# Finishing the last row: PSUM accumulators, Vector adds and turn-back waits for the final blocks

A Trainium2 kernel in raw Bass, reviewed for correctness before it was run.

## The reference

~~~python
import numpy as np
import jax
import jax.numpy as jnp
def _softmax(x, axis=-1):
    return jax.nn.softmax(x, axis=axis)
def _gelu(x):
    return jax.nn.gelu(x, approximate=True)
def _silu(x):
    return jax.nn.silu(x)
def _sigmoid(x):
    return jax.nn.sigmoid(x)
def _layernorm(x, axis=-1, eps=1e-05):
    m = jnp.mean(x, axis=axis, keepdims=True)
    v = jnp.var(x, axis=axis, keepdims=True)
    return (x - m) / jnp.sqrt(v + eps)
def _scatter_add(tgt, idx, src, axis=0):
    return tgt.at[idx].add(src)
def _segment_sum(src, seg, n):
    return jax.ops.segment_sum(src, seg, n)
kernel_name = 'mk_adj_resnorm_d1_adj_r2_6f2131'
def setup_inputs(seed: int=0):
    np.random.seed(seed)
    _w = jnp.asarray
    def _rec_inputs():
        import jax
        import jax.numpy as jnp
        _gk = jax.random.key(seed)
        x = 0.5 + 0.2887 * jax.random.normal(jax.random.fold_in(_gk, 1), (4096, 256), jnp.float32)
        _a = jax.random.bernoulli(jax.random.fold_in(_gk, 2), 0.00195312, (4096, 4096))
        _a = jnp.logical_or(_a, jnp.eye(4096, dtype=bool))
        _af = _a.astype(jnp.float32)
        _af = _af * jax.random.uniform(jax.random.fold_in(_gk, 3), (4096, 4096), jnp.float32, 0.05, 1)
        adj = _af
        return (x, adj)
    x, adj = _rec_inputs()
    def _L0_gnn_setup():
        import jax, jax.numpy as jnp
        import numpy as np
        N = 4096
        IN_C = 256
        OUT_C = 256
        key = jax.random.key(seed)
        k1, k2, k3 = jax.random.split(key, 3)
        adj_matrix = jax.random.uniform(k1, (N, N), dtype=jnp.float32)
        x = jax.random.uniform(k2, (N, IN_C), dtype=jnp.float32)
        weight = jax.random.uniform(k3, (IN_C, OUT_C), dtype=jnp.float32) / 4 - 0.125
        return {'x': x, 'adj_matrix': adj_matrix, 'weight': weight}
    _L0_gnn_all = _L0_gnn_setup()
    _L0_gnn_in = {k: v for k, v in _L0_gnn_all.items() if k in ('weight',)}
    del _L0_gnn_all
    return {'x': x, 'adj': adj, 'L0_gnn_weight': _L0_gnn_in['weight']}
def reference(x, adj, L0_gnn_weight):
    import jax
    import jax.numpy as jnp
    def _L0_gnn_ref(x, adj_matrix, weight):
        import jax, jax.numpy as jnp
        import numpy as np
        N = 4096
        IN_C = 256
        OUT_C = 256
        n = adj_matrix.shape[0]
        deg = jnp.sum(adj_matrix, axis=1)
        dinv = (deg + 1.0) ** (-0.5)
        aug = dinv[:, None] * (adj_matrix + jnp.eye(n, dtype=adj_matrix.dtype)) * dinv[None, :]
        return jax.nn.relu(aug @ x @ weight)
    x = _layernorm(x + _L0_gnn_ref(x, adj, L0_gnn_weight), axis=-1)
    return x
_drawn_inputs = setup_inputs
def setup_inputs(seed=0):
    import zlib
    import numpy as np
    out = dict(_drawn_inputs(seed))
    spreads = {}
    factors = {}
    for name, (base, spread) in spreads.items():
        noise = np.random.default_rng([zlib.crc32(name.encode()), seed]).standard_normal(out[name].shape)
        drawn = base * np.exp(spread * noise) if base else spread * noise
        out[name] = jnp.asarray(drawn.astype(out[name].dtype))
    for name, factor in factors.items():
        out[name] = (out[name] * factor).astype(out[name].dtype)
    return out
~~~

## The kernel before

This version failed with a data race:

~~~text
PsumBankConflict: PSUM bank conflict (core 0): DVE READ(z00) and the earlier PE WRITE(z00) both use PSUM bank 0, partitions 0-31, and nothing orders them: the earlier instruction is PE instruction #1691 and engine DVE is only synchronized with PE instructions through #1688. Two engines may not access one 2048-byte PSUM bank within the same 32-partition quadrant at the same time, reads included and whether or not their bytes overlap (here partitions 0-127 on PE and 0-127 on DVE): the bank is one single-ported RAM per partition and the hardware does not arbitrate. On trn2 the NEFF runs to completion and NRT reports TRAINIUM_NC_ERROR_TYPE_PSUM_COLLISION (NRT_EXEC_COMPLETED_WITH_ERR, code 1004), a colliding read can return corrupted data and a colliding Activation or DVE write is mostly dropped; measured for every pairing of a PE write, an Activation read or write and a DVE read or write in one block, clean across quadrants and across banks. Order the two with a semaphore wait, or put them on different banks. (neuron-cc's scheduler fences such pairs, in a pass concourse does not run; Tile serializes the accesses to each PSUM bank.)
Prior Instruction I-4162 :  PE Matmult out=[dt.float32@z00_set+256:[[512, 128], [1, 256]]] in=[dt.float32r@hi_set+256:[[4096, 128], [1, 256]], dt.float32r@y_set+12544:[[16384, 128], [1, 128]]] start_tensor_calc=False stop_tensor_calc=False tile_size=(128, 128) tile_position=(0, 0) 
[cut]
~~~

~~~python
import concourse.bass as bass
from concourse import mybir
from contextlib import ExitStack
P = 128
N = 4096
C = 256
CT = C // P
R = 512
T = R // P
B = N // R
BLK = T * R
HALF = BLK // 2
EPS = 1e-5
RAW_SLOTS = 4
SPLIT_SLOTS = 2
NAT_SLOTS = 3
XT_SLOTS = 2
X_SLOTS = 5
EARLY = 3
def low(k):
    return max(k + 1, 2)
def start(k):
    return sum(low(r) for r in range(k))
def upper(k):
    return sum(B - low(r) for r in range(k))
STREAM1 = [(0, 0), (1, 0), (2, 0), (0, 1), (1, 1), (2, 1), (3, 0), (2, 2),
           (3, 1), (3, 2), (4, 0), (3, 3), (4, 1), (4, 2), (4, 3), (5, 0), (4, 4)]
STREAM1 += [(k, j) for k in range(B) for j in range(low(k)) if (k, j) not in STREAM1]
AHEAD = [3, 7, 11, 16]
def place(k, j):
    return STREAM1.index((k, j))
BY_VECTOR = [1, 3, 5, upper(1) + 1, upper(1) + 3, upper(1) + 5, upper(2) + 4]
PHASE1 = start(B)
TOTAL = B * B
ORDER = [3, 6, 2, 5, 1, 4, 0]
def schedule():
    rows = [(k, [(place(k, j), j) for j in range(low(k))]) for k in range(B)]
    n = PHASE1
    for k in ORDER:
        rows.append((k, [(n + i, low(k) + i) for i in range(B - low(k))]))
        n += B - low(k)
    return rows
def nat_turns(k):
    left, slots = B - 1 - k, k - 1 if k > EARLY else k + 1
    turns = [left // slots + (i < left % slots) for i in range(slots)]
    return turns + [0] * (k + 1 - slots)
def build(nc, at, nat, xt, w, x, out):
    f32 = mybir.dt.float32
    f32r = mybir.dt.float32r
    ALU = mybir.AluOpType
    ACT = mybir.ActivationFunctionType
    AX = mybir.AxisListType
    ctx = ExitStack()
    with ctx:
        def sb(name, shape, dt=f32):
            return ctx.enter_context(nc.sbuf_tensor(name, shape, dt))
        def bank(name):
            return ctx.enter_context(nc.psum_tensor(name, [P, 512], f32))
        def sem(name):
            return ctx.enter_context(nc.semaphore(name))
        raw = sb("raw", [P, RAW_SLOTS * BLK])
        hi = sb("hi", [P, SPLIT_SLOTS * BLK], f32r)
        lo = sb("lo", [P, SPLIT_SLOTS * BLK], f32r)
        hi_f = hi[:, :].bitcast(f32)
        natx = sb("natx", [P, NAT_SLOTS * BLK])
        y = sb("y", [P, N // P, 2, C], f32r)
        y_f = y[:, :, :, :].bitcast(f32)
        xw = sb("xw", [P, N // P, C])
        colsum = sb("colsum", [P, BLK])
        folded = sb("folded", [P, R])
        xts = sb("xts", [P, XT_SLOTS, CT, R])
        ws = sb("ws", [P, CT, C])
        ones = sb("ones", [P, 1])
        ident = sb("ident", [P, P])
        natsum = sb("natsum", [P, B, T, B])
        natdeg = sb("natdeg", [P, T])
        deg = sb("deg", [P, T])
        root = sb("root", [P, 2, T])
        inv = sb("inv", [P, T])
        tmp = sb("tmp", [P, T])
        dinv = sb("dinv", [P, N // P])
        stats = sb("stats", [P, 2, T, 6])
        moments = sb("moments", [P, 2, T, 2])
        var = sb("var", [P, 2, T])
        rstd = sb("rstd", [P, T])
        zmain = [[bank(f"z{s}{c}") for c in range(CT)] for s in range(2)]
        side = [bank(f"side{h}") for h in range(2)]
        deg_bank = bank("degsum")
        w_loaded = sem("w_loaded")
        xt_loaded = [sem(f"xt_loaded{s}") for s in range(XT_SLOTS)]
        raw_loaded = [sem(f"raw_loaded{s}") for s in range(RAW_SLOTS)]
        nat_loaded = [sem(f"nat_loaded{s}") for s in range(NAT_SLOTS)]
        x_loaded = [sem(f"x_loaded{s}") for s in range(X_SLOTS)]
        stored = [sem(f"stored{s}") for s in range(X_SLOTS)]
        raw_ready = sem("raw_ready")
        ident_zero = sem("ident_zero")
        ident_ready = sem("ident_ready")
        consts = sem("consts")
        xw_done = sem("xw_done")
        xw_copied = sem("xw_copied")
        diag_ready = sem("diag_ready")
        hi_ready = sem("hi_ready")
        lo_ready = sem("lo_ready")
        halves_used = sem("halves_used")
        summed = sem("summed")
        fold_done = sem("fold_done")
        nat_summed = sem("nat_summed")
        nat_summed_v = sem("nat_summed_v")
        deg_summed = sem("deg_summed")
        var_ready = sem("var_ready")
        root_ready = sem("root_ready")
        dinv_ready = sem("dinv_ready")
        yhi_ready = sem("yhi_ready")
        y_ready = sem("y_ready")
        z_copied = sem("z_copied")
        z_added = sem("z_added")
        turned = sem("turned")
        relu_done = sem("relu_done")
        normed = sem("normed")
        step = sem("step")
        DIAG = [place(k, k) for k in range(B)]
        ROWS = schedule()
        FINISH = [B - 1] + ORDER
        HALVES = [(0, T // 2), (T // 2, T)]
        LAST = [ROWS[B - 1 + e][1][-1][0] for e in range(B)]
        SUMMED = {place(k, j): start(k) - k + max(j, 1) for k in range(B) for j in range(low(k))}
        def raw_at(n, a=0, size=BLK):
            return raw[:, bass.ds((n % RAW_SLOTS) * BLK + a, size)]
        def split_at(tensor, n, a=0, size=BLK):
            return tensor[:, bass.ds((n % SPLIT_SLOTS) * BLK + a, size)]
        def zbanks(g):
            return side if g == 2 else zmain[g % 2]
        def zt(k):
            return xw[:, k * T:(k + 1) * T, :].rearrange("p t c -> p (t c)").rearrange(
                "p (c r) -> p c r", c=CT)
        def xslot(e):
            s = e % X_SLOTS
            return natx[:, s * T * C:(s + 1) * T * C].rearrange("p (t c) -> p t c", c=C)
        def relu_slot(e):
            return xts[:, e % XT_SLOTS, :, :].rearrange("p c r -> p (c r)").rearrange(
                "p (t c) -> p t c", c=C)
        def sweep(eng, start, stop, body):
            if stop - start >= 3:
                with eng.Fori(start, stop) as n:
                    body(n)
            else:
                for n in range(start, stop):
                    body(n)
        block = ctx.enter_context(nc.Block())
        @block.sync
        def _(sp):
            sp.dma_start(ws[:, :, :], w).then_inc(w_loaded, 16)
            def load_xt(b):
                if b >= XT_SLOTS:
                    sp.wait_ge(xw_done, 2 * (b - XT_SLOTS) + 2)
                sp.dma_start(xts[:, b % XT_SLOTS, :, :], xt[b]).then_inc(xt_loaded[b % XT_SLOTS], 16)
            def load_raw(n):
                if n >= RAW_SLOTS:
                    sp.wait_ge(lo_ready, 2 * (n - RAW_SLOTS) + 2)
                    if n - RAW_SLOTS <= DIAG[4]:
                        sp.wait_ge(summed, SUMMED[n - RAW_SLOTS])
                sp.dma_start(raw_at(n), at[n]).then_inc(raw_loaded[n % RAW_SLOTS], 16)
            def load_nat(m):
                if m >= NAT_SLOTS:
                    former = m - NAT_SLOTS
                    vector = sum(v <= former for v in BY_VECTOR)
                    if former in BY_VECTOR:
                        sp.wait_ge(nat_summed_v, vector)
                    else:
                        sp.wait_ge(nat_summed, former - vector + 1)
                s = m % NAT_SLOTS
                sp.dma_start(natx[:, s * BLK:(s + 1) * BLK], nat[m]).then_inc(nat_loaded[s], 16)
            def load_nats(k, first, stop):
                for i in range(first, stop):
                    load_nat(upper(k) + i)
            load_xt(0)
            load_xt(1)
            load_raw(0)
            load_raw(3)
            for i in range(B - low(0)):
                load_nat(i)
                if i + 2 < B - 2:
                    load_xt(i + 2)
            load_raw(1)
            load_xt(6)
            load_raw(2)
            load_xt(7)
            load_raw(4)
            load_nats(1, 0, 6)
            load_raw(5)
            load_nats(2, 0, 3)
            load_raw(7)
            load_raw(6)
            load_nats(2, 3, 5)
            load_raw(8)
            load_nats(3, 0, 1)
            load_raw(9)
            load_nats(3, 1, 2)
            load_raw(11)
            load_nats(3, 2, 3)
            load_raw(10)
            load_nats(3, 3, 4)
            load_raw(12)
            load_nats(4, 0, 1)
            load_raw(13)
            load_nats(4, 1, 2)
            load_raw(14)
            load_nats(4, 2, 3)
            load_raw(16)
            load_raw(15)
            for k in range(5, B):
                i = 0
                for j, turns in enumerate(nat_turns(k)):
                    if place(k, j) > DIAG[4]:
                        load_raw(place(k, j))
                    load_nats(k, i, i + turns)
                    i += turns
            sp.wait_ge(nat_summed, upper(B) - len(BY_VECTOR))
            def load_x(e):
                if e >= X_SLOTS:
                    sp.wait_ge(stored[e % X_SLOTS], 16 * (e // X_SLOTS))
                sp.dma_start(xslot(e), x[FINISH[e]]).then_inc(x_loaded[e % X_SLOTS], 16)
            def store(e):
                for a, b in [(0, T)] if e < B - 1 else HALVES:
                    sp.wait_ge(normed, T * e + b)
                    sp.dma_start(out[FINISH[e]][:, a:b, :], xslot(e)[:, a:b, :]).then_inc(stored[e % X_SLOTS], 16)
            for e in range(X_SLOTS):
                load_x(e)
            n = PHASE1
            for e in range(B):
                stop = min(TOTAL, LAST[e] + RAW_SLOTS + 5)
                for i in range(n, stop):
                    load_raw(i)
                n = max(n, stop)
                store(e)
                if e + X_SLOTS < B:
                    load_x(e + X_SLOTS)
            for s in range(X_SLOTS):
                sp.wait_ge(stored[s], 16 * (len(range(s, B, X_SLOTS)) + (s == (B - 1) % X_SLOTS)))
        @block.gpsimd
        def _(pool):
            nc.gpsimd.memset(ident[:, :], 0.0).then_inc(ident_zero, 1)
            pool.wait_ge(ident_zero, 1)
            nc.gpsimd.affine_select(out=ident[:, :], in_=ident[:, :], compare_op=ALU.not_equal, fill=1.0,
                                    base=0, pattern=[[-1, P]], channel_multiplier=1).then_inc(ident_ready, 1)
            with pool.Fori(0, TOTAL // RAW_SLOTS) as i:
                for s in range(RAW_SLOTS):
                    pool.wait_ge(raw_loaded[s], 16 * (i + 1))
                    pool.sem_inc(raw_ready, 1)
        @block.scalar
        def _(act):
            def round_hi(n):
                act.wait_ge(raw_ready, n + 1)
                for h in range(2):
                    if not isinstance(n, int) or n >= SPLIT_SLOTS:
                        act.wait_ge(halves_used, 2 * (n - SPLIT_SLOTS) + h + 1)
                    nc.scalar.activation(split_at(hi, n, h * HALF, HALF), raw_at(n, h * HALF, HALF),
                                         ACT.Copy).then_inc(hi_ready, 1)
            def round_diag(k):
                act.wait_ge(diag_ready, k + 1)
                round_hi(DIAG[k])
            def sum_nat(k, i):
                m = upper(k) + i
                s = m % NAT_SLOTS
                act.wait_ge(nat_loaded[s], 16 * (m // NAT_SLOTS + 1))
                if m == 0:
                    act.wait_ge(consts, 1)
                for t in range(T):
                    a = natx[:, s * BLK + t * R:s * BLK + (t + 1) * R]
                    last = nc.scalar.activation(a, a, ACT.Copy, accum_out=natsum[:, k, t, i:i + 1])
                last.then_inc(nat_summed, 1)
            def copy_xw(b):
                for h in range(2):
                    act.wait_ge(xw_done, 2 * b + h + 1)
                    nc.scalar.activation(xw[:, b * T + 2 * h:b * T + 2 * h + 2, :], side[h][:, :],
                                         ACT.Copy).then_inc(xw_copied, 1)
            def take_root(i, src, a=0, b=T):
                act.wait_ge(var_ready, i + 1)
                nc.scalar.activation(root[:, i % 2, a:b], src[:, a:b], ACT.Sqrt).then_inc(root_ready, 1)
            def hi_of_y(k):
                act.wait_ge(dinv_ready, k + 1)
                for t in range(k * T, (k + 1) * T):
                    nc.scalar.activation(y[:, t, 0, :], xw[:, t, :], ACT.Copy,
                                         scale=dinv[:, t:t + 1]).then_inc(yhi_ready, 1)
            def round_y(k):
                take_root(k, deg[:, :])
                hi_of_y(k)
            def copy_z(k):
                act.wait_ge(halves_used, 2 * place(k, low(k) - 1) + 2)
                act.wait_ge(y_ready, k + 1)
                for c in range(CT):
                    last = nc.scalar.activation(zt(k)[:, c, :], zbanks(k)[c][:, :], ACT.Copy)
                last.then_inc(z_copied, 1)
            def relu(e, a=0, b=T):
                k = FINISH[e]
                if e >= XT_SLOTS:
                    act.wait_ge(var_ready, B + e - XT_SLOTS + 1)
                for t in range(a, b):
                    act.wait_ge(turned, T * e + t // 2 * 2 + 2)
                    nc.scalar.activation(relu_slot(e)[:, t, :], side[t // 2][:, t % 2 * C:(t % 2 + 1) * C],
                                         ACT.Relu, scale=dinv[:, k * T + t:k * T + t + 1]).then_inc(relu_done, 1)
            act.wait_ge(consts, 1)
            nc.scalar.activation(root[:, 0, 0:1], ones[:, :], ACT.Sqrt)
            copy_xw(0)
            copy_xw(1)
            sum_nat(0, 0)
            copy_xw(2)
            round_diag(0)
            copy_xw(3)
            sum_nat(0, 2)
            copy_xw(4)
            sum_nat(0, 4)
            copy_xw(5)
            round_y(0)
            round_hi(1)
            sum_nat(1, 0)
            copy_xw(6)
            round_hi(2)
            sum_nat(1, 2)
            copy_xw(7)
            sum_nat(1, 4)
            round_hi(3)
            round_y(1)
            round_diag(1)
            sum_nat(2, 0)
            sum_nat(2, 1)
            round_hi(5)
            copy_z(0)
            round_hi(6)
            copy_z(1)
            sum_nat(2, 2)
            sum_nat(2, 3)
            round_diag(2)
            round_y(2)
            sum_nat(3, 0)
            round_hi(8)
            sum_nat(3, 1)
            round_hi(9)
            copy_z(2)
            sum_nat(3, 2)
            round_hi(10)
            sum_nat(3, 3)
            round_y(3)
            round_diag(3)
            sum_nat(4, 0)
            round_hi(12)
            round_hi(13)
            copy_z(3)
            sum_nat(4, 1)
            round_hi(14)
            sum_nat(4, 2)
            round_hi(15)
            round_y(4)
            round_diag(4)
            for k in range(5, B):
                n0 = start(k)
                i = 0
                first = 0
                for j, turns in enumerate(nat_turns(k)[:k]):
                    if turns or j < 2:
                        if place(k, j) > DIAG[4]:
                            round_hi(place(k, j))
                        first = j + 1
                    if j == 1:
                        copy_z(k - 1)
                    for _ in range(turns):
                        sum_nat(k, i)
                        i += 1
                sweep(act, n0 + first, n0 + k, round_hi)
                round_y(k)
                round_diag(k)
            n = PHASE1
            for busy in sorted({PHASE1, *(n + 2 for n in LAST[:-1]), *(n + 4 for n in LAST[:-1])}):
                sweep(act, n, busy + 1, round_hi)
                n = busy + 1
                if busy == PHASE1:
                    copy_z(B - 1)
                for e in range(B - 1):
                    if busy == LAST[e] + 4:
                        take_root(B + e, var[:, e % 2, :])
                    if busy == LAST[e] + 2:
                        relu(e)
            sweep(act, n, TOTAL, round_hi)
            for h, (a, b) in enumerate(HALVES):
                relu(B - 1, a, b)
                take_root(2 * B - 1 + h, var[:, (B - 1) % 2, :], a, b)
        @block.vector
        def _(dve):
            chain = [0]
            def link(instruction):
                chain[0] += 1
                instruction.then_inc(step, 1)
                dve.wait_ge(step, chain[0])
            nc.vector.memset(ones[:, :], 1.0)
            nc.vector.memset(natsum[:, :, :, :], 0.0).then_inc(consts, 1)
            def wait_block(n):
                if isinstance(n, int) and n in AHEAD:
                    dve.wait_ge(raw_loaded[n % RAW_SLOTS], 16 * (n // RAW_SLOTS + 1))
                else:
                    dve.wait_ge(raw_ready, n + 1)
            def add_identity(k):
                n = DIAG[k]
                wait_block(n)
                if k == 0:
                    dve.wait_ge(ident_ready, 1)
                s = n % RAW_SLOTS * BLK
                a = raw[:, s:s + (T - 1) * (R + P)].rearrange("p (u c) -> p u c", u=T - 1)[:, :, 0:P]
                b = raw[:, s + (T - 1) * (R + P):s + BLK]
                nc.vector.tensor_tensor(a, a, ident[:, :].unsqueeze(1).broadcast_to([P, T - 1, P]), ALU.add)
                nc.vector.tensor_tensor(b, b, ident[:, :], ALU.add).then_inc(diag_ready, 1)
                dve.wait_ge(diag_ready, k + 1)
            def sum_first(k):
                if k < 2:
                    add_identity(k)
                if k:
                    dve.wait_ge(fold_done, k)
                wait_block(place(k, 1))
                nc.vector.tensor_tensor(colsum[:, :], raw_at(place(k, 0)), raw_at(place(k, 1)),
                                        ALU.add).then_inc(summed, 1)
            def sum_next(n, former):
                wait_block(n)
                dve.wait_ge(summed, former)
                nc.vector.tensor_tensor(colsum[:, :], colsum[:, :], raw_at(n), ALU.add).then_inc(summed, 1)
            def sum_nat(k, i):
                m = upper(k) + i
                s = m % NAT_SLOTS
                dve.wait_ge(nat_loaded[s], 16 * (m // NAT_SLOTS + 1))
                nc.vector.tensor_reduce(natsum[:, k, :, i],
                                        natx[:, s * BLK:(s + 1) * BLK].rearrange("p (t r) -> p t r", t=T),
                                        AX.X, ALU.add).then_inc(nat_summed_v, 1)
            def fold(k):
                dve.wait_ge(summed, SUMMED[place(k, low(k) - 1)])
                link(nc.vector.tensor_tensor(colsum[:, 0:HALF], colsum[:, 0:HALF], colsum[:, HALF:BLK], ALU.add))
                if k:
                    dve.wait_ge(deg_summed, k)
                nc.vector.tensor_tensor(folded[:, :], colsum[:, 0:R], colsum[:, R:2 * R],
                                        ALU.add).then_inc(fold_done, 1)
            def take_half(n, h):
                dve.wait_ge(hi_ready, 2 * n + h + 1)
                nc.vector.tensor_tensor(split_at(lo, n, h * HALF, HALF), raw_at(n, h * HALF, HALF),
                                        split_at(hi_f, n, h * HALF, HALF), ALU.subtract).then_inc(lo_ready, 1)
            def take_lo(n):
                take_half(n, 0)
                take_half(n, 1)
            def refine(i, d, result, a=0, b=T):
                dve.wait_ge(root_ready, i + 1)
                dve.wait_ge(var_ready, i + 1)
                link(nc.vector.reciprocal(inv[:, a:b], root[:, i % 2, a:b]))
                link(nc.vector.scalar_tensor_tensor(out=tmp[:, a:b], in0=inv[:, a:b], scalar=-0.5, in1=inv[:, a:b],
                                                    op0=ALU.mult, op1=ALU.mult))
                link(nc.vector.tensor_tensor(tmp[:, a:b], tmp[:, a:b], d[:, a:b], ALU.mult))
                return nc.vector.scalar_tensor_tensor(out=result[:, a:b], in0=tmp[:, a:b], scalar=1.5,
                                                      in1=inv[:, a:b], op0=ALU.add, op1=ALU.mult)
            def scale_factors(k):
                dve.wait_ge(nat_summed, upper(k + 1) - sum(v < upper(k + 1) for v in BY_VECTOR))
                if k < EARLY:
                    dve.wait_ge(nat_summed_v, sum(v < upper(k + 1) for v in BY_VECTOR))
                link(nc.vector.tensor_reduce(natdeg[:, :], natsum[:, k, :, :], AX.X, ALU.add))
                dve.wait_ge(deg_summed, k + 1)
                nc.vector.tensor_tensor(deg[:, :], deg_bank[:, 0:T], natdeg[:, :], ALU.add).then_inc(var_ready, 1)
                refine(k, deg, dinv[:, k * T:(k + 1) * T]).then_inc(dinv_ready, 1)
            def lo_of_y(k):
                dve.wait_ge(dinv_ready, k + 1)
                for t in range(k * T, (k + 1) * T):
                    dve.wait_ge(yhi_ready, t + 1)
                    last = nc.vector.scalar_tensor_tensor(out=y[:, t, 1, :], in0=xw[:, t, :],
                                                          scalar=dinv[:, t:t + 1], in1=y_f[:, t, 0, :],
                                                          op0=ALU.mult, op1=ALU.subtract)
                last.then_inc(y_ready, 1)
            def add_z(e, a=0, b=T):
                g = B - 1 + e
                z = zt(FINISH[e])
                dve.wait_ge(halves_used, 2 * LAST[e] + (2 if b == T else 0))
                dve.wait_ge(z_copied, FINISH[e] + 1)
                for c in range(CT):
                    last = nc.vector.tensor_tensor(z[:, c, a * P:b * P], z[:, c, a * P:b * P],
                                                   zbanks(g)[c][:, a * P:b * P], ALU.add)
                last.then_inc(z_added, 1)
            def residual(e, tiles):
                xe = xslot(e)
                dve.wait_ge(x_loaded[e % X_SLOTS], 16 * (e // X_SLOTS + 1))
                for t in tiles:
                    dve.wait_ge(relu_done, T * e + t + 1)
                    last = nc.vector.tensor_tensor(xe[:, t, :], xe[:, t, :], relu_slot(e)[:, t, :], ALU.add)
                link(last)
                for t in tiles:
                    last = nc.vector.bn_stats(stats[:, e % 2, t, :], xe[:, t, :])
                link(last)
                for t in tiles:
                    last = nc.vector.bn_aggr(moments[:, e % 2, t, :], stats[:, e % 2, t, :])
                link(last)
            def variance(e, a=0, b=T):
                nc.vector.tensor_scalar(var[:, e % 2, a:b], moments[:, e % 2, a:b, 1], EPS, None,
                                        ALU.add).then_inc(var_ready, 1)
            def normalise(e, i, a=0, b=T):
                xe = xslot(e)
                link(refine(i, var[:, e % 2, :], rstd, a, b))
                for t in range(a, b):
                    nc.vector.tensor_scalar(xe[:, t, :], xe[:, t, :], moments[:, e % 2, t, 0:1], rstd[:, t:t + 1],
                                            ALU.subtract, ALU.mult).then_inc(normed, 1)
            sum_first(0)
            fold(0)
            sum_nat(0, 1)
            take_lo(0)
            sum_nat(0, 3)
            sum_nat(0, 5)
            scale_factors(0)
            lo_of_y(0)
            take_lo(1)
            sum_first(1)
            fold(1)
            sum_nat(1, 1)
            take_lo(2)
            sum_nat(1, 3)
            sum_nat(1, 5)
            scale_factors(1)
            take_half(3, 0)
            lo_of_y(1)
            take_half(3, 1)
            sum_first(2)
            take_lo(4)
            add_identity(2)
            sum_next(7, SUMMED[7] - 1)
            take_lo(5)
            fold(2)
            take_lo(6)
            sum_nat(2, 4)
            scale_factors(2)
            take_half(7, 0)
            lo_of_y(2)
            take_half(7, 1)
            sum_first(3)
            take_lo(8)
            sum_next(9, SUMMED[9] - 1)
            take_lo(9)
            add_identity(3)
            sum_next(11, SUMMED[11] - 1)
            fold(3)
            take_lo(10)
            scale_factors(3)
            lo_of_y(3)
            take_lo(11)
            sum_first(4)
            take_lo(12)
            take_lo(13)
            sum_next(13, SUMMED[13] - 1)
            sum_next(14, SUMMED[14] - 1)
            take_lo(14)
            add_identity(4)
            sum_next(16, SUMMED[16] - 1)
            fold(4)
            take_lo(15)
            scale_factors(4)
            lo_of_y(4)
            take_lo(16)
            for k in range(5, B):
                n0 = start(k)
                sum_first(k)
                done = n0
                if n0 == DIAG[4]:
                    done = n0 + 1
                take_lo(done)
                for n in range(n0 + 2, done + 3):
                    sum_next(n, n - 1 - k)
                def middle(n, k=k):
                    take_lo(n)
                    sum_next(n + 2, n + 1 - k)
                sweep(dve, done + 1, n0 + k - 2, middle)
                take_lo(n0 + k - 2)
                add_identity(k)
                sum_next(n0 + k, n0 - 1)
                fold(k)
                take_lo(n0 + k - 1)
                scale_factors(k)
                lo_of_y(k)
                take_lo(n0 + k)
            n = PHASE1
            for busy in sorted({n + after for n in LAST[:-1] for after in (1, 2, 3, 4)}):
                sweep(dve, n, busy + 1, take_lo)
                n = busy + 1
                for e in range(1, B - 1):
                    if busy == LAST[e] + 1:
                        add_z(e)
                for e in range(B - 1):
                    if busy == LAST[e] + 2:
                        residual(e, (0, 1))
                    elif busy == LAST[e] + 3:
                        residual(e, (2, 3))
                        variance(e)
                    elif busy == LAST[e] + 4:
                        normalise(e, B + e)
            sweep(dve, n, TOTAL, take_lo)
            for h, (a, b) in enumerate(HALVES):
                add_z(B - 1, a, b)
                residual(B - 1, range(a, b))
                variance(B - 1, a, b)
                normalise(B - 1, 2 * B - 1 + h, a, b)
        @block.tensor
        def _(pe):
            def multiply_x(b):
                s = b % XT_SLOTS
                if b == 0:
                    pe.wait_ge(w_loaded, 16)
                pe.wait_ge(xt_loaded[s], 16 * (b // XT_SLOTS + 1))
                for h in range(2):
                    if b:
                        pe.wait_ge(xw_copied, 2 * (b - 1) + h + 1)
                    for q in range(2):
                        t = 2 * h + q
                        for c in range(CT):
                            last = nc.tensor.matmul(side[h][:, q * C:(q + 1) * C],
                                                    xts[:, s, c, t * P:(t + 1) * P], ws[:, c, :],
                                                    start=(c == 0), stop=(c == CT - 1))
                    last.then_inc(xw_done, 1)
            def sum_degrees(k):
                pe.wait_ge(fold_done, k + 1)
                if k == 0:
                    pe.wait_ge(consts, 1)
                else:
                    pe.wait_ge(var_ready, k)
                for t in range(T):
                    last = nc.tensor.matmul(deg_bank[:, t:t + 1], folded[:, t * P:(t + 1) * P], ones[:, :],
                                            start=True, stop=True)
                last.then_inc(deg_summed, 1)
            def multiply(g, n, j, first, last):
                z = zbanks(g)
                if first and g == 2:
                    pe.wait_ge(xw_copied, 2 * B)
                elif first and 3 <= g < B + 2:
                    pe.wait_ge(z_copied, g - 1)
                elif first and g >= B + 2:
                    pe.wait_ge(z_added, g - B - 1)
                pe.wait_ge(y_ready, j + 1)
                for h in range(2):
                    pe.wait_ge(lo_ready, 2 * n + h + 1)
                    for u in range(h * T // 2, (h + 1) * T // 2):
                        a = n % SPLIT_SLOTS * BLK + u * R
                        opens, closes = first and u == 0, last and u == T - 1
                        for c in range(CT):
                            y_hi = y[:, j * T + u, 0, c * P:(c + 1) * P]
                            y_lo = y[:, j * T + u, 1, c * P:(c + 1) * P]
                            nc.tensor.matmul(z[c][:, :], y_hi, hi[:, a:a + R], start=opens, stop=False)
                            nc.tensor.matmul(z[c][:, :], y_hi, lo[:, a:a + R], start=False, stop=False)
                            done = nc.tensor.matmul(z[c][:, :], y_lo, hi[:, a:a + R], start=False, stop=closes)
                    done.then_inc(halves_used, 1)
            def multiply_last():
                g, (k, blocks) = len(ROWS) - 1, ROWS[-1]
                z = zbanks(g)
                for r, (a, b) in enumerate(HALVES):
                    for n, j in blocks[-2:]:
                        pe.wait_ge(y_ready, j + 1)
                        for u in range(T):
                            if r == 0:
                                pe.wait_ge(lo_ready, 2 * n + u // (T // 2) + 1)
                            if r == 1 and n == TOTAL - 2 and u == T // 2:
                                turn_back(B - 1, 0, T // 2)
                            at = n % SPLIT_SLOTS * BLK + u * R
                            closes = r == 1 and n == TOTAL - 1 and u == T - 1
                            for c in range(CT):
                                y_hi = y[:, j * T + u, 0, c * P:(c + 1) * P]
                                y_lo = y[:, j * T + u, 1, c * P:(c + 1) * P]
                                zr = z[c][:, a * P:b * P]
                                h, l = hi[:, at + a * P:at + b * P], lo[:, at + a * P:at + b * P]
                                nc.tensor.matmul(zr, y_hi, h, start=False, stop=False)
                                nc.tensor.matmul(zr, y_hi, l, start=False, stop=False)
                                done = nc.tensor.matmul(zr, y_lo, h, start=False, stop=closes)
                    done.then_inc(halves_used, 2)
            def turn_back(e, a=0, b=T):
                k = FINISH[e]
                if e:
                    pe.wait_ge(z_added, e + (a > 0))
                    pe.wait_ge(relu_done, T * e)
                else:
                    pe.wait_ge(z_copied, B)
                    pe.wait_ge(xw_copied, 2 * B)
                for t in range(a, b):
                    for c in range(CT):
                        s = t % 2 * C + c * P
                        last = nc.tensor.transpose(side[t // 2][:, s:s + P], zt(k)[:, c, t * P:(t + 1) * P],
                                                   ident[:, :])
                    last.then_inc(turned, 1)
            for b in range(B - 2):
                multiply_x(b)
            for n, (k, j) in enumerate(STREAM1):
                if n == 0:
                    sum_degrees(0)
                for row in range(1, B):
                    if n == DIAG[row] - 1:
                        sum_degrees(row)
                multiply(k, n, j, j == 0, j == low(k) - 1)
                if n == 0:
                    multiply_x(B - 2)
                    multiply_x(B - 1)
            for g in range(B, len(ROWS)):
                k, blocks = ROWS[g]
                for n, j in blocks:
                    if n < TOTAL - 2:
                        multiply(g, n, j, (n, j) == blocks[0], (n, j) == blocks[-1])
                    for e in range(B - 1):
                        if n == LAST[e] + 1:
                            turn_back(e)
            multiply_last()
            turn_back(B - 1, T // 2, T)
def kernel(x, adj, L0_gnn_weight):
    import numpy as np
    import concourse.bacc as bacc
    from concourse.bass_utils import run_bass_kernel_spmd
    x, adj, weight = (np.asarray(a) for a in (x, adj, L0_gnn_weight))
    tiles = adj.reshape(B, T, P, B, T, P)
    numbered = sorted((n, k, j) for k, blocks in schedule() for n, j in blocks)
    stream = [(k, j) for _, k, j in numbered]
    summed_only = [(k, j) for k in range(B) for j in range(low(k), B)]
    at = np.stack([tiles[k, :, :, j].transpose(3, 2, 0, 1).reshape(P, BLK) for k, j in stream])
    nat = np.stack([tiles[k, :, :, j].transpose(1, 0, 2, 3).reshape(P, BLK) for k, j in summed_only])
    xt = np.ascontiguousarray(x.reshape(B, R, 2, P).transpose(0, 3, 2, 1))
    xn = np.ascontiguousarray(x.reshape(B, T, P, C).transpose(0, 2, 1, 3))
    wn = np.ascontiguousarray(weight.reshape(2, P, C).transpose(1, 0, 2))
    nc = bacc.Bacc("TRN2", target_bir_lowering=False, num_devices=1)
    arrays = {"in_at": at, "in_nat": nat, "in_xt": xt, "in_w": wn, "in_x": xn}
    aps = [nc.dram_tensor(name, a.shape, mybir.dt.from_np(a.dtype), kind="ExternalInput").ap()
           for name, a in arrays.items()]
    aps.append(nc.dram_tensor("out", xn.shape, mybir.dt.float32, kind="ExternalOutput").ap())
    build(nc, *aps)
    r = run_bass_kernel_spmd(nc, [arrays], core_ids=[0])
    got = r.results[0]["out"]
    return np.ascontiguousarray(got.transpose(0, 2, 1, 3)).reshape(N, C)
~~~

## The change

The last output row no longer accumulates all six of its blocks in one PSUM pair. Its first four blocks close at n = 61 in `zmain[0]`, and the Vector engine adds them into the SBUF row early. The last two blocks are accumulated in the other pair, `zbanks(2 * B - 1)`, one half of the columns after the other. The first half can then be added, turned back and normalised while the Tensor engine still works on the second half.

~~~diff
--- before.py
+++ after.py
@@ -466,12 +466,11 @@
                     last = nc.vector.scalar_tensor_tensor(out=y[:, t, 1, :], in0=xw[:, t, :],
                                                           scalar=dinv[:, t:t + 1], in1=y_f[:, t, 0, :],
                                                           op0=ALU.mult, op1=ALU.subtract)
                 last.then_inc(y_ready, 1)
-            def add_z(e, a=0, b=T):
-                g = B - 1 + e
+            def add_z(e, g, n, a=0, b=T):
                 z = zt(FINISH[e])
-                dve.wait_ge(halves_used, 2 * LAST[e] + (2 if b == T else 0))
+                dve.wait_ge(halves_used, 2 * n + 2)
                 dve.wait_ge(z_copied, FINISH[e] + 1)
                 for c in range(CT):
                     last = nc.vector.tensor_tensor(z[:, c, a * P:b * P], z[:, c, a * P:b * P],
                                                    zbanks(g)[c][:, a * P:b * P], ALU.add)
@@ -579,9 +578,9 @@
                 sweep(dve, n, busy + 1, take_lo)
                 n = busy + 1
                 for e in range(1, B - 1):
                     if busy == LAST[e] + 1:
-                        add_z(e)
+                        add_z(e, B - 1 + e, LAST[e])
                 for e in range(B - 1):
                     if busy == LAST[e] + 2:
                         residual(e, (0, 1))
                     elif busy == LAST[e] + 3:
@@ -589,10 +588,11 @@
                         variance(e)
                     elif busy == LAST[e] + 4:
                         normalise(e, B + e)
             sweep(dve, n, TOTAL, take_lo)
+            add_z(B - 1, 2 * B - 2, TOTAL - 3)
             for h, (a, b) in enumerate(HALVES):
-                add_z(B - 1, a, b)
+                add_z(B - 1, 2 * B - 1, TOTAL - 2 + h, a, b)
                 residual(B - 1, range(a, b))
                 variance(B - 1, a, b)
                 normalise(B - 1, 2 * B - 1 + h, a, b)
         @block.tensor
@@ -643,10 +643,11 @@
                             nc.tensor.matmul(z[c][:, :], y_hi, lo[:, a:a + R], start=False, stop=False)
                             done = nc.tensor.matmul(z[c][:, :], y_lo, hi[:, a:a + R], start=False, stop=closes)
                     done.then_inc(halves_used, 1)
             def multiply_last():
-                g, (k, blocks) = len(ROWS) - 1, ROWS[-1]
-                z = zbanks(g)
+                _, blocks = ROWS[-1]
+                z = zbanks(2 * B - 1)
+                pe.wait_ge(z_added, B - 2)
                 for r, (a, b) in enumerate(HALVES):
                     for n, j in blocks[-2:]:
                         pe.wait_ge(y_ready, j + 1)
                         for u in range(T):
@@ -654,22 +655,23 @@
                                 pe.wait_ge(lo_ready, 2 * n + u // (T // 2) + 1)
                             if r == 1 and n == TOTAL - 2 and u == T // 2:
                                 turn_back(B - 1, 0, T // 2)
                             at = n % SPLIT_SLOTS * BLK + u * R
-                            closes = r == 1 and n == TOTAL - 1 and u == T - 1
+                            opens = n == TOTAL - 2 and u == 0
+                            closes = n == TOTAL - 1 and u == T - 1
                             for c in range(CT):
                                 y_hi = y[:, j * T + u, 0, c * P:(c + 1) * P]
                                 y_lo = y[:, j * T + u, 1, c * P:(c + 1) * P]
                                 zr = z[c][:, a * P:b * P]
                                 h, l = hi[:, at + a * P:at + b * P], lo[:, at + a * P:at + b * P]
-                                nc.tensor.matmul(zr, y_hi, h, start=False, stop=False)
+                                nc.tensor.matmul(zr, y_hi, h, start=opens, stop=False)
                                 nc.tensor.matmul(zr, y_hi, l, start=False, stop=False)
                                 done = nc.tensor.matmul(zr, y_lo, h, start=False, stop=closes)
                     done.then_inc(halves_used, 2)
             def turn_back(e, a=0, b=T):
                 k = FINISH[e]
                 if e:
-                    pe.wait_ge(z_added, e + (a > 0))
+                    pe.wait_ge(z_added, e if e < B - 1 else B - 1 + b // (T // 2))
                     pe.wait_ge(relu_done, T * e)
                 else:
                     pe.wait_ge(z_copied, B)
                     pe.wait_ge(xw_copied, 2 * B)
@@ -694,9 +696,9 @@
             for g in range(B, len(ROWS)):
                 k, blocks = ROWS[g]
                 for n, j in blocks:
                     if n < TOTAL - 2:
-                        multiply(g, n, j, (n, j) == blocks[0], (n, j) == blocks[-1])
+                        multiply(g, n, j, (n, j) == blocks[0], (n, j) == blocks[-1] or n == TOTAL - 3)
                     for e in range(B - 1):
                         if n == LAST[e] + 1:
                             turn_back(e)
             multiply_last()
~~~

## The check

The check is the build for the chip, then a run in the instruction-level simulator with its race detector on. The run must end, and the outputs must be finite and agree with the reference within bounds. The ways it can end:

A. it passes
B. a data race: two accesses to the same memory (SBUF, PSUM or DRAM) that nothing orders, a PSUM bank conflict among them
C. a semaphore race: a wait that different increments can meet, or an increment or clear that is not ordered with a wait and can change what the wait sees
D. deadlock or hang: instructions wait on each other for ever, whether the build finds the cycle, the simulator stops, or the run times out
E. NaN or inf turns up in an output or on the way
F. wrong values: finite, but they differ from the reference by more than the check allows
G. a read of memory that was never written or still holds another tile's data, or an access out of bounds
H. the build refuses the kernel: no space, an operand or instruction that the hardware rules do not allow, or a check of the builder such as low-precision accumulation
I. the chip stops the program with an error

## The review, before the run

**Numbers.** B = 8, T = 4, PHASE1 = 37, TOTAL = 64. LAST = [36, 40, 41, 46, 48, 54, 57, 63]. The last row is g = 14, k = 0, with blocks 58 to 63. `zbanks(14)` is `zmain[0]` (z00, z01) and `zbanks(15)` is `zmain[1]` (z10, z11).

**Taking over zmain[1].** Its last user is g = 13 (e = 6). `add_z(6)` brings `z_added` to 6, and `pe.wait_ge(z_added, B - 2)` waits for 6. Safe.

**zmain[0].** Block 61 closes the group through `n == TOTAL - 3`. `add_z(B - 1, 2 * B - 2, TOTAL - 3)` waits for `halves_used` 124, which is exactly blocks 0 to 61. No later matmul writes this pair. Safe.

**zmain[1] between the halves.** `z = zbanks(2 * B - 1)` is chosen once, outside the loop over r. Both halves therefore go to z10 and z11, as `z[c][:, a * P:b * P]`: columns 0–255 for r = 0 and 256–511 for r = 1.
- After r = 0 the Tensor engine raises `halves_used` to 126. `add_z(B - 1, 2 * B - 1, TOTAL - 2 + h, a, b)` with h = 0 waits for 126, then reads z10 and z11.
- The Tensor engine does not pause there. It issues r = 1, n = 62, u = 0 and 1, which is 2 × 2 × 3 = 12 matmuls into z10 and z11. Only then does it reach `turn_back(B - 1, 0, T // 2)` and its wait for `z_added` 8.
- Nothing orders those 12 writes with the Vector read. The columns are disjoint, but bank and quadrants are the same. The Trainium skill's PSUM page says a collision is judged by bank and 32-partition quadrant, not by address.

The earlier report has this same shape. Its write is at `z00+256`, with `y_set+12544` = 24·512 + 256, so t = 24, j = 6, u = 0, the low part. That is the third matmul of r = 1. The Vector engine was ordered only through the last matmul of r = 0. The change moves the pair from z00/z01 to z10/z11 and leaves the two halves sharing banks.

**SBUF row z on the Vector engine.** The new full-width `add_z` writes `z[:, c, 0:512]`. The next call reads `z[:, c, 0:256]` after waiting only on `halves_used` 126 and `z_copied`.
- The Tensor engine has waited only for `z_added` 6 by then, so 126 does not imply that the Vector engine's own write (the seventh increment) has landed.
- Elsewhere the code guards such dependences with `link` or a wait on its own semaphore.
- The Trainium skill's VectorE page says the drain between instructions does not make a same-engine read-after-write safe. This is a second unordered pair, at the same instruction. The h = 1 call is covered by the `link` waits in `residual`.

**Counts.** `z_added` runs 1 to 6, then 7 (full add), 8 and 9. `B - 1 + b // (T // 2)` gives 8 for b = 2 and 9 for b = 4. `halves_used` ends at 124 + 2 + 2 = 128, which the h = 1 wait needs. All match.

**Deadlock.** `take_lo(63)` precedes the new add. `round_hi(63)` needs at most 124, which block 61 provides. The Tensor engine waits for `z_added` 8, which needs only 126. No cycle.

**Written-bits.** `opens` is true at n = 62, u = 0 in both halves. The second start clears the whole bank's bits but no data, and the r = 0 half is already complete. Start and stop pair up in each half. Values are safe.

**Numerics and other buffers.** The sum is only split into partial sums added in fp32. `side`, `relu_slot`, `xslot` and the stores keep their earlier ordering.

**Least trust.** z10 and z11 between `halves_used` 126 and the `z_added` 8 wait deserve the least. Separate banks for the two halves would order them, as would a Tensor wait for `z_added` 8 before r = 1. The Vector add would also need a wait for `z_added` 7.

Chances: A 3%, B 94%, C 0.5%, D 0.5%, E 0.3%, F 0.7%, G 0.4%, H 0.4%, I 0.2%.

Forecast: B

## The result

The version failed with a data race.

~~~text
RaceCondition: Single-core race (core 0)
READ(xw) without proper synchronization with prior op WRITE(xw) which is DVE instruction #438, but this READ is only synchronized with DVE instructions through #437.
Prior Instruction I-2151 : DVE TensorTensor wait:S[z_copied]>=1 out=[dt.float32@xw_set:[[8192, 128], [1, 512]]] in=[dt.float32@xw_set:[[8192, 128], [1, 512]], dt.float32@z00_set:[[512, 128], [1, 512]]] op=AluOpType.add 
Current Instruction I-2155 : DVE TensorTensor wait:S[z_copied]>=1 out=[dt.float32@xw_set:[[8192, 128], [1, 256]]] in=[dt.float32@xw_set:[[8192, 128], [1, 256]], dt.float32@z10_set:[[512, 128], [1, 256]]] op=AluOpType.add 
~~~

## The repair

A later version passed the same check. Against the failing version:

~~~diff
--- before.py
+++ after.py
@@ -590,8 +590,9 @@
                         normalise(e, B + e)
             sweep(dve, n, TOTAL, take_lo)
             add_z(B - 1, 2 * B - 2, TOTAL - 3)
+            dve.wait_ge(z_added, B - 1)
             for h, (a, b) in enumerate(HALVES):
-                add_z(B - 1, 2 * B - 1, TOTAL - 2 + h, a, b)
+                add_z(B - 1, 2 * B - 1 + h, TOTAL - 2 + h, a, b)
                 residual(B - 1, range(a, b))
                 variance(B - 1, a, b)
                 normalise(B - 1, 2 * B - 1 + h, a, b)
@@ -645,9 +646,9 @@
                     done.then_inc(halves_used, 1)
             def multiply_last():
                 _, blocks = ROWS[-1]
-                z = zbanks(2 * B - 1)
-                pe.wait_ge(z_added, B - 2)
                 for r, (a, b) in enumerate(HALVES):
+                    z = zbanks(2 * B - 1 + r)
+                    pe.wait_ge(z_added, B - 2 + r)
                     for n, j in blocks[-2:]:
                         pe.wait_ge(y_ready, j + 1)
                         for u in range(T):
~~~

## Which parts matter

Each of these was run through the same check:

- only the part of the repair at lines 593 to 594 (from `for h, (a, b) in enumerate(HALVES):`) of the failing version: failed with a data race ("PsumBankConflict: PSUM bank conflict (core 0): DVE READ(z10) and the earlier PE WRITE(z10) both use PSUM bank 2, partitions 0-31, and nothing orders them: the earlier instruction is PE instruction #1697 and engine DVE is only synchronized with PE instructions through #1688. Two engines may not access one 2048-byte PSUM bank within the same 32-partition quadrant at the same time, reads included and whether or not their bytes overlap (here partitions 0-127 on PE and 0-127 on DVE): the bank is one single-ported RAM per partition and the hardware does not ar")
- only the part of the repair at lines 648 to 651 (from `z = zbanks(2 * B - 1)`) of the failing version: failed with a data race, as before

## Why

**The reported race.** The change splits the last row's sum in SBUF into three adds. `add_z(B - 1, 2 * B - 2, TOTAL - 3)` adds `zmain[0]` into all 512 columns of `z[:, c]`, a view of `xw`. The first trip of `for h, (a, b) in enumerate(HALVES):` then calls `add_z` again, with a = 0 and b = 2. It reads and rewrites columns 0 to 255 of the same `z`.

The message shows this pair. The prior write is the c = 0 add over 512 columns with z00. The current read is the c = 0 add over 256 columns with z10. In the previous version the two `add_z` calls of this row touched disjoint columns and the last writer before them was `copy_z`, so this dependence is new.

The second call waits twice: `dve.wait_ge(halves_used, 2 * n + 2)` with n = 62, which is 126, and `z_copied` at 1, which is the wait printed. Neither covers the full-width add:
- The 126 comes from the last matmul of r = 0. By then the Tensor engine has waited for `lo_ready` 128, so it implies that all of `take_lo(63)` is complete. Counted back in code order, the instruction before the first full add is `take_half(63, 1)`, which fits "through #437" with the write at #438.
- In `multiply_last` before that point, the Tensor engine has waited for `z_added` 6 only. The full add raises it to 7.

**The second fault behind it.** `z = zbanks(2 * B - 1)` stands outside the loop over r, so both halves use z10 and z11. After `halves_used` 126 the Tensor engine issues 12 matmuls of r = 1 before `turn_back(B - 1, 0, T // 2)` waits for `z_added` 8. The Vector add of h = 0 may read the same banks meanwhile.

**What the runs of parts show.** With only the Vector part of the repair, the `xw` report is gone and the bank conflict on z10 appears: PE #1697 against synchronisation through #1688. Counting three matmuls per c and six per u from #1689, #1697 is the third matmul of u = 1, c = 0. With only the Tensor part the check still ends in a data race, whose text is not printed. Both parts are therefore needed.

**Why the repair cures.** `dve.wait_ge(z_added, B - 1)` waits for 7, the increment on the c = 1 full add, before either half is read. That is a real completion wait. `zbanks(2 * B - 1 + r)` sends r = 1 to zmain[0], so the Vector engine reads z10 and z11 while the Tensor engine writes z00 and z01. `pe.wait_ge(z_added, B - 2 + r)` waits for 7 at r = 1, so zmain[0] is not overwritten before the full add has read it. At r = 0 it is the old wait for 6. The `+ h` in the Vector call makes the h = 1 add read the pair that r = 1 now writes.

**Not settled.** The new wait and the `+ h` were run together, never apart. That the wait alone clears the `xw` report is read from the code. One Vector instruction carries both hazards in the failing version; the evidence does not show why the checker spoke of `xw` first, or whether z10 was already being rewritten in that run.

## On a chip

The bank conflict could do harm where the two accesses coincide: by the tool's own text, a colliding read can return corrupted data and the run ends with code 1004. For the reported `xw` pair, the Trainium skill's VectorE page says that same-engine program order does not make a read after a write safe, but also that one intervening Vector instruction removed the stale reads measured there. The c = 1 add stands between these two, so visible damage from that pair alone is not established.

## The review in hindsight

The review forecast the right letter and described the reported pair: the full-width `add_z` writes `z[:, c, 0:512]`, the next call reads `z[:, c, 0:256]`, and the wait for `halves_used` 126 does not imply the seventh `z_added` increment. The step that decided it was asking which increment the Tensor engine had last waited for, and finding 6. Its remark that the Vector add needs a wait for `z_added` 7 matches a line the repair adds.

It ranked the two hazards the other way round. The z10 and z11 conflict was called least trustworthy, and the SBUF pair came second; the tool reported the SBUF pair. The run with only the Vector part shows that the bank conflict was real as well.

One gap lies in "Separate banks for the two halves would order them". The only other main pair is zmain[0], which the full-width add still has to read, so using that pair for r = 1 also needs a Tensor wait for `z_added` 7 first. The repair has that wait and the review did not mention it.

## What to carry to other kernels

When one accumulation is split into several adds that touch the same bytes of an SBUF row, check that each later add is ordered after the earlier one by a wait that covers the earlier add or by an explicit drain; a wait on the producer of the other operand need not cover it, even on the same engine. When a result is drained in column halves while the Tensor engine continues, count PSUM by bank and quadrant: unordered accesses by two engines to disjoint columns of one bank and quadrant still conflict. After finding one unordered pair, search the same instruction for others, since the failing run here reported one of the two.
